# A change to a kernel

A Trainium2 kernel in raw Bass. Each change is traced through the code before it is run; then its result is given, and at the end why.

## The inputs

From the reference program:

~~~python
kernel_name = 'mk_gnn_ffn_d2_gnn_r8_1ed52c'
~~~

The reference program's inputs, by name, type and shape:

~~~text
x: float32 [6250, 256]
src: int32 [106250]
dst: int32 [106250]
edge_weight: float32 [106250]
L0_gnn_W6: float32 [256, 256]
L0_gnn_b6: float32 [256]
L0_gnn_W7: float32 [256, 256]
L0_gnn_b7: float32 [256]
L0_gnn_Wp: float32 [256, 256]
L0_gnn_bp: float32 [256]
L0_ffn_Wr: float32 [256, 8]
L0_ffn_br: float32 [8]
L0_ffn_W1: float32 [8, 256, 512]
L0_ffn_b1: float32 [8, 512]
L0_ffn_W2: float32 [8, 512, 256]
L0_ffn_b2: float32 [8, 256]
L0_ffn_gamma: float32 [256]
L0_ffn_beta: float32 [256]
L1_gnn_W1: float32 [256, 256]
L1_gnn_b1: float32 [256]
L1_gnn_W2: float32 [256, 256]
L1_gnn_b2: float32 [256]
L1_ffn_gate_w: float32 [256, 8]
L1_ffn_gate_b: float32 [8]
L1_ffn_w1: float32 [8, 256, 1024]
L1_ffn_b1: float32 [8, 1024]
L1_ffn_w2: float32 [8, 1024, 256]
L1_ffn_b2: float32 [8, 256]
~~~

## The kernel

This version passes the check below. Parts that the changes do not touch are left out, as marked.

~~~python
import concourse.bass as bass
from concourse import mybir
from contextlib import ExitStack
N = 6250
D = 256
NE = 106250
P = 128
NT = -(-N // P)
NP = NT * P
LAST = N - (NT - 1) * P
U = 7
RL = 4 * U
GROUPS = ((0, 2), (2, 4), (4, 5), (5, 6), (6, 7))
NI = NT // U
KC = D // P
ROW1 = D + 4
Q = 4
RS_ = 8
PX = (NT - 1) * D // (Q * ROW1)
ROUND = RS_ + PX
PXT = -(-PX * Q * ROW1 // D)
# ... lines 22 to 36 left out
BK = 4
EC = NB * P
E0, F0 = 8, 512
E1, F1 = 8, 1024
FC0, FC1 = F0 // P, F1 // P
CAP = -(-(5 * N) // (4 * E1))
RB = -(-CAP // P)
LASTR = CAP - (RB - 1) * P
HALF = (CAP + 1) // 2
DUMP = E1 * CAP
CLEAR = -(-DUMP // (16 * P))
GT = U * P
DG = D + E1
# ... lines 50 to 69 left out
def gnn_ffn(nc, x, src, dst, edge_weight, W6, b6, W7, b7, Wp, bp, Wr, br, W1a, b1a, W2a, b2a, gamma, beta,
# ... lines 71 to 77 left out
    tab1 = nc.dram_tensor("tab1", [NP, ROW1], f32).ap()
# ... lines 79 to 81 left out
    slots_x = nc.dram_tensor("slots_x", [DUMP + NP, ROW1], f32).ap()
# ... lines 83 to 87 left out
    with ctx:
# ... lines 89 to 92 left out
        X = sb("X", [P, NT * D])
        ACC = sb("ACC", [P, (NT + 1) * D])
# ... lines 95 to 99 left out
        XIN = sb("XIN", [P, U * D])
        XT = sb("XT", [P, U * D])
# ... lines 102 to 108 left out
        IDN = sb("IDN", [P, P])
# ... lines 110 to 129 left out
        IDB = sb("IDB", [P, 2 * RB], i32)
# ... lines 131 to 148 left out
        GWS = sb("GWS", [P, KC * E1])
        CNT = sb("CNT", [P, NT])
        FILL = sb("FILL", [P, ROW1])
        GBS = sb("GBS", [P, E1])
        GSUM = sb("GSUM", [P, E1])
        B1S = sb("B1S", [P, 2 * FC0])
        B1L = sb("B1L", [P, E1 * FC1])
        PSA = ctx.enter_context(nc.psum_tensor("PSA", [P, 8 * 512], f32))
        PS = [PSA[:, b * 512:(b + 1) * 512] for b in range(8)]
        def slot_t(u):
            return PS[u % BK][:, 0:D]
        def slot_o(u):
            return PS[BK + u % BK][:, 0:D]
# ... lines 162 to 174 left out
        ROWS = [WORK[:, j * ROW1:(j + 1) * ROW1] for j in range(RS_ * Q)]
        DEGO = WORK[:, 0:RS_ * Q * ROW1].rearrange("p (j w) -> p j w", w=ROW1)
        ROWS_X = [X[:, j * ROW1:(j + 1) * ROW1] for j in range(PX * Q)]
        DEGO_X = X[:, 0:PX * Q * ROW1].rearrange("p (j w) -> p j w", w=ROW1)
        DIB = WORK[:, RS_ * Q * ROW1:RS_ * Q * ROW1 + NPW]
        DIB_END = DIB[:, NP:NPW]
        DEGROW = DIB[0:2, :]
        assert RS_ * Q * ROW1 + NPW <= 14912
# ... lines 183 to 189 left out
        SELD, PLACES = PS[6][:, 0:Q * W], PS[7][:, 0:P]
# ... lines 191 to 201 left out
        HID = [XIN, XT]
# ... lines 203 to 206 left out
        XG = [WORK[:, RS_ * Q * ROW1 + k * D:RS_ * Q * ROW1 + (k + 1) * D] for k in range(2)]
        W1S = WORK[:, 0:2 * KC * F0]
        W2S = WORK[:, 2048:2048 + 2 * FC0 * D]
        XT0 = WORK[:, 4096:4096 + KC * GT]
        H0 = WORK[:, 5888:5888 + 2 * FC0 * GT]
        B2P = ACC[:, 0:2 * D]
        H1 = WORK[:, 0:FC1 * CAP]
        XT1 = WORK[:, 7824:7824 + KC * CAP]
        YS = WORK[:, 9780:9780 + 2 * RB * D]
        W1L = ACC[:, 0:2 * KC * F1]
        W2L = ACC[:, 4096:4096 + 2 * FC1 * D]
        RBF = ACC[:, 8192:8192 + 2 * RB * ROW1]
# ... lines 219 to 221 left out
        WGT = MV[:, 0:2 * RB]
        NX = NT * E1
# ... lines 224 to 227 left out
        NY = E1 * (NT + len(GROUPS))
# ... lines 229 to 232 left out
        RING = [WORK[:, u * ROW1:(u + 1) * ROW1] for u in range(RL)]
        RINGS = WORK[:, 0:RL * ROW1].rearrange("p (u d) -> p u d", d=ROW1)
        assert RL * ROW1 <= 8960
# ... lines 236 to 252 left out
        s_xin, s_xtp, s_xt = sem("tile_in"), sem("tile_transposed"), sem("transposed_tile_copied")
# ... lines 254 to 276 left out
        s_up, s_hid = sem("up_product"), sem("hidden_ready")
# ... lines 278 to 287 left out
        s_lw = [sem(f"expert_loaded_{k}") for k in range(2)]
        s_1t, s_1x, s_1u = sem("rows_transposed"), sem("rows_copied"), sem("up1_product")
        s_1h, s_1d, s_1y = sem("hidden1_ready"), sem("down1_product"), sem("y_taken")
# ... lines 291 to 297 left out
        NU = 2 * FC0 * 2
        NU1 = FC1 * 2
        PARTS = ((0, RB - 1, P), (RB - 1, RB, LASTR))
# ... lines 301 to 318 left out
        def by_expert(v):
            return v.rearrange("p (t e) -> p t e", e=E1)
# ... lines 321 to 333 left out
        def slot_f(t, n):
            return PS[8 - turned(n) + t % turned(n)][:, 0:D]
        def slot_p(t):
            return PS[t % BK][:, 0:D]
        def slot_6(t):
            return PS[t % 3][:, 0:DG]
        def slot_n(n):
            return PS[4 + n % 2][:, 0:D]
        def slot_g(n):
            return PS[6][:, n * E1:(n + 1) * E1]
        def gate_of(j):
            return PS[3]
        def counts_of(v, j):
            first, end = GROUPS[j]
            return v[:, E1 * (U * first + j):E1 * (U * end + j + 1)]
        def slots_of(v, j):
            return counts_of(v, j).rearrange("p (e s) -> p s e", e=E1)
# ... lines 351 to 356 left out
        def slot_d(t):
            return PS[3 + t % 3][:, 0:D]
        @block.sync
        def _(sp):
# ... lines 361 to 396 left out
            sp.dma_start(GBS[:, :], gate_b.rearrange("(a d) -> a d", a=1).to_broadcast([P, E1])).then_inc(s_par, 16)
# ... lines 398 to 406 left out
            sp.dma_start(tab1_v[:, :, D:ROW1], DOX[:, :].rearrange("p (h c) -> p h c", c=4)).then_inc(s_dost, 16)
            sp.wait_ge(s_const, 13)
            for k in range(CLEAR):
                sp.dma_start(slots_x[k * 16 * P:(k + 1) * 16 * P, :].rearrange("(t p) d -> p t d", p=P),
                             FILL[:, :].rearrange("p (a d) -> p a d", a=1).to_broadcast([P, 16, ROW1])).then_inc(s_zf, 16)
            with nc.allow_non_contiguous_dma(reason="8192 elements, once"):
                for e in range(E1):
                    sp.dma_start(B1L[:, e * FC1:(e + 1) * FC1], b1[e].rearrange("(f p) -> p f", p=P))\
# ... lines 415 to 433 left out
            for k, e in enumerate(chosen):
                sp.dma_start(W1S[:, k * KC * F0:(k + 1) * KC * F0].rearrange("p (k f) -> p k f", k=KC),
                             W1a[bass.ds(e, 1), :, :].rearrange("e (k p) f -> p (e k) f", p=P)).then_inc(s_fw, 16)
                with nc.allow_non_contiguous_dma(reason="512 elements, once"):
                    sp.dma_start(B1S[:, k * FC0:(k + 1) * FC0],
                                 b1a[bass.ds(e, 1), :].rearrange("e (f p) -> p (e f)", p=P)).then_inc(s_fw, 16)
            for k, e in enumerate(chosen):
                sp.dma_start(W2S[:, k * FC0 * D:(k + 1) * FC0 * D].rearrange("p (k f) -> p k f", k=FC0),
# ... lines 442 to 450 left out
            def load_expert(e):
                k = e % 2
                sp.dma_start(W1L[:, k * KC * F1:(k + 1) * KC * F1].rearrange("p (k f) -> p k f", k=KC),
                             w1[e].rearrange("(k p) f -> p k f", p=P)).then_inc(s_lw[k], 16)
                sp.dma_start(W2L[:, k * FC1 * D:(k + 1) * FC1 * D].rearrange("p (k f) -> p k f", k=FC1),
                             w2[e].rearrange("(k p) f -> p k f", p=P)).then_inc(s_lw[k], 16)
                sp.dma_start(B2L[k][:, :], b2[e:e + 1, :].to_broadcast([P, D])).then_inc(s_lw[k], 16)
# ... lines 458 to 469 left out
            for e in range(E1):
                k = e % 2
                if e >= 2:
                    sp.wait_ge(s_1y, RB * (e - 1))
                if e:
                    load_expert(e)
                for r0, r1, rows in PARTS:
                    sp.dma_start(RBF[0:rows, (k * RB + r0) * ROW1:(k * RB + r1) * ROW1]
                                 .rearrange("p (r d) -> p r d", d=ROW1),
                                 slots_x[e * CAP + r0 * P:e * CAP + (r1 - 1) * P + rows, :]
                                 .rearrange("(r p) d -> p r d", p=rows)).then_inc(s_lw[k], 16)
        @block.gpsimd
        def _(po):
            for tile, value in ((IDN, 0.0), (ONE, 1.0), (EPSL, EPS_LN), (EPSD, EPS_DEG), (ZERO, 0.0), (VALID, 1.0)):
                po.memset(tile[:, :], value).then_inc(s_const, 1)
            po.memset(FILL[:, 0:D], 0.0).then_inc(s_const, 1)
            po.memset(FILL[:, D:ROW1], float(N)).then_inc(s_const, 1)
# ... lines 487 to 489 left out
            po.affine_select(out=IDN[:, :], in_=IDN[:, :], compare_op=ALU.not_equal, fill=1.0, base=0,
# ... lines 491 to 495 left out
            def gather_edges(layer, tab, width):
                for g in range(NGR):
# ... lines 498 to 507 left out
                    for k, rows in enumerate(rows_of(layer, g)):
                        c = Q * g + k
                        po.indirect_dma_start(
                            out=rows[:, 0:width], out_offset=None, in_=tab[:, :],
# ... lines 512 to 553 left out
            gather_edges(0, tab1, ROW1)
            gather_wide(tab1, ROW1)
# ... lines 556 to 564 left out
            po.iota(E8I.bitcast(i32), pattern=[[0, NT], [1, E1]], base=0, channel_multiplier=0).then_inc(s_nid, 1)
# ... lines 566 to 574 left out
            def tokens(n):
                rows = min(P, CAP - n % RB * P)
                col = n // RB % 2 * RB + n % RB
                return rows, bass.IndirectOffsetOnAxis(ap=IDB[0:rows, col:col + 1].bitcast(u32), axis=0)
            po.wait_ge(s_by, 16 * NI)
            po.wait_ge(s_out, 16 * (NI + 1))
            for n in range(E1 * RB + BEHIND):
                if n < E1 * RB:
                    rows, which = tokens(n)
                    po.wait_ge(s_idb, n // RB + 1)
                    if n >= U:
                        po.wait_ge(s_sum, n - U + 1)
                    po.indirect_dma_start(out=XIN[0:rows, n % U * D:(n % U + 1) * D], out_offset=None,
                                          in_=before_y[:, :], in_offset=which).then_inc(s_xg[n % U], 16)
                if n >= BEHIND:
                    m = n - BEHIND
                    rows, which = tokens(m)
                    col = m // RB % 2 * RB + m % RB
                    po.wait_ge(s_sum, m + 1)
                    po.indirect_dma_start(out=out[:, :], out_offset=which, in_=YS[0:rows, col * D:(col + 1) * D],
                                          in_offset=None, bounds_check=N - 1, oob_is_err=False)\
                        .then_inc(s_ys[m // RB % 2], 16)
            for k in range(2):
                po.wait_ge(s_ys[k], 16 * RB * (E1 // 2))
        @block.tensor
        def _(pe):
# ... lines 601 to 603 left out
            for a, blk in enumerate((E_SF, E_DF, E_W)):
                for k in range(NB):
                    last = pe.transpose(PS[2 * a + k // 4][:, (k % 4) * P:(k % 4 + 1) * P], blk[:, k * P:(k + 1) * P],
                                        IDN[:, :])
                last.then_inc(s_et, 1)
            pe.wait_ge(s_es, 1)
            hsrc = PS[0][0:LOW, 0:HIGH]
# ... lines 611 to 625 left out
            for g in range(NGR):
                k, n = divmod(g, RS_)
# ... lines 628 to 631 left out
                last = degree_sums(PS[1 + k % 4][0:2, n * W:(n + 1) * W], EWO[:, 2 * Q * g:2 * Q * (g + 1)],
# ... lines 633 to 638 left out
            with pe.If(window_count(ENG.PE, NG) > 0):
                with pe.Fori(0, NGR) as g:
                    extra = window_count(ENG.PE, g)
                    with pe.If(extra > 0):
                        with pe.Fori(0, extra):
                            pe.wait_ge(s_dmx, pe.snap(wide))
                            degree_sums(PS[1][0:2, 0:W], EWX, SDG).then_inc(s_dpe, 1)
# ... lines 646 to 652 left out
            def product(chosen, tiles, h):
                for j, rows in enumerate(tiles):
                    last = pe.matmul(PS[h][:, 0:D], chosen[:, j * P:(j + 1) * P], rows[:, 0:D],
                                     start=(j == 0), stop=(j == Q - 1))
                return last
            def turn_node(n):
# ... lines 659 to 662 left out
                for c in range(KC):
                    rows = X[:, n * D + c * P:n * D + (c + 1) * P] if n < NT else \
                        WG[:, (n - NT) * DG + c * P:(n - NT) * DG + (c + 1) * P]
                    last = pe.transpose(slot_n(n)[:, c * P:(c + 1) * P], rows, IDN[:, :])
                last.then_inc(s_lt, 1)
            def gate_node(n):
                if n < NT + KC:
                    pe.wait_ge(s_lc, n + 1)
                for c in range(KC):
                    last = pe.matmul(slot_g(n), XG[n % 2][:, c * P:(c + 1) * P] if n < NT + KC else ONE[:, :],
                                     GWS[:, c * E1:(c + 1) * E1], start=(c == 0), stop=(c == KC - 1))
                last.then_inc(s_gate, 1)
            def gate_step(g):
                n, turn = divmod(g, 3)
# ... lines 677 to 689 left out
                        gate_step(g)
                with pe.If(window_count(ENG.PE, NG) > 0):
                    with pe.Fori(0, NGR) as g:
                        extra = window_count(ENG.PE, g)
                        with pe.If(extra > 0):
                            pe.wait_ge(s_rr, pe.snap(turn))
                            pe.nop()
                            pe.reg_add(turn, turn, 16 * Q)
                            with pe.Fori(0, extra):
                                pe.wait_ge(s_mx, pe.snap(more))
                                product(SELX, ROWS[0:Q], 0).then_inc(s_pe, 1)
                                pe.reg_add(more, more, 1)
                        pe.nop()
                    pe.nop()
                pe.wait_ge(s_sums, layer + 1)
            def turn_sums(t, n):
                if t >= turned(n):
                    pe.wait_ge(s_ft, NT * n + t - turned(n) + 1)
                for c in range(KC):
                    last = pe.transpose(slot_f(t, n)[:, c * P:(c + 1) * P], sums(t)[:, c * P:(c + 1) * P], IDN[:, :])
                last.then_inc(s_tt, 1)
            def tile_products(w, used, taken, n):
                for t in range(BK - 1):
                    turn_sums(t, n)
                for t in range(NT):
                    if t + BK - 1 < NT:
                        turn_sums(t + BK - 1, n)
                    pe.wait_ge(s_ft, NT * n + t + 1)
                    if t >= BK:
                        pe.wait_ge(taken, t - BK + 1)
                    for c in range(KC):
                        last = pe.matmul(slot_p(t), FT[t % BK][:, c * P:(c + 1) * P], w[:, c * D:(c + 1) * D],
                                         start=(c == 0), stop=(c == KC - 1))
                    last.then_inc(used, 1)
            pe.wait_ge(s_span, 1)
            sum_edges(0)
            tile_products(WA, s_u2, s_a2, 0)
            pe.wait_ge(s_a2, NT)
            sum_edges(1)
            def third_up(i):
                pe.wait_ge(s_ft, NT + U * (i + 1))
                for n in range(4 * i, 4 * i + 4):
                    hf, fo = n // 2 % 2, n % 2
                    if n >= 3:
                        pe.wait_ge(s_h7, n - 2)
                    for c in range(KC):
                        last = pe.matmul(PS[n % 3][:, 0:GT // 2], WB[:, c * D + fo * P:c * D + (fo + 1) * P],
                                         SFT[i % 2][:, c * GT + hf * (GT // 2):c * GT + (hf + 1) * (GT // 2)],
                                         start=(c == 0), stop=(c == KC - 1))
                    last.then_inc(s_u3, 1)
            def third_down(i):
                pe.wait_ge(s_h7, 4 * (i + 1))
                for u in range(U):
                    t = U * i + u
                    if t >= 3:
                        pe.wait_ge(s_a3, t - 3 + 1)
                    for c in range(KC):
                        last = pe.matmul(slot_d(t), H7T[i % 2][:, c * GT + u * P:c * GT + (u + 1) * P],
                                         WC[:, c * D:(c + 1) * D], start=(c == 0), stop=(c == KC - 1))
                    last.then_inc(s_d3, 1)
                    if i + 2 < NI:
                        turn_sums(t + 2 * U, 1)
            pe.wait_ge(s_w, 48)
            for t in range(2 * U):
                turn_sums(t, 1)
            third_up(0)
            for i in range(NI):
                if i + 1 < NI:
                    third_up(i + 1)
                third_down(i)
            pe.wait_ge(s_a3, NT)
            pe.wait_ge(s_run, 1)
            for c in range(KC):
                for k in range(2):
                    pe.matmul(PS[5][:, c:c + 1], RUN[k][:, c * P:(c + 1) * P], ONE[:, 0:1], start=(k == 0), stop=False)
                last = pe.matmul(PS[5][:, c:c + 1], ONE[:, :], NEG, start=False, stop=True)
            last.then_inc(s_tot, 1)
            pe.wait_ge(s_par, 144)
            pe.wait_ge(s_mean, 1)
            for c in range(KC):
# ... lines 770 to 785 stand in the diff
                    fe, hf = q // 2, q % 2
                    if q >= 4:
                        pe.wait_ge(s_hid, NU * i + q - 3)
                    for c in range(KC):
                        w = ((fe // FC0) * KC + c) * F0 + (fe % FC0) * P
                        last = pe.matmul(PS[q % 4][:, 0:GT // 2], W1S[:, w:w + P],
                                         XT0[:, c * GT + hf * (GT // 2):c * GT + (hf + 1) * (GT // 2)],
# ... lines 793 to 814 stand in the diff
                down_products(i)
            pe.wait_ge(s_od, NT)
            sum_edges(2)
            pe.wait_ge(s_w2, 64)
            tile_products(WA, s_u5, s_a5, 2)
            pe.wait_ge(s_a5, NT)
            sum_edges(3)
            def positions(j):
                a, b = 0, E1 * (U * (GROUPS[j][1] - GROUPS[j][0]) + 1)
                if j:
                    pe.wait_ge(s_pos, j)
                pe.wait_ge(s_oh, j + 1)
                pe.matmul(gate_of(j)[:, 256:256 + b - a], TRI[:, :], counts_of(OH, j), start=True, stop=False)
                pe.matmul(gate_of(j)[:, 256:256 + b - a], ONE[:, :], counts_of(CUM, j), start=False, stop=True)\
                    .then_inc(s_cum, 1)
            pe.wait_ge(s_lc, NT + KC + 4)
            for t in range(BK - 1):
                turn_sums(t, 3)
            for t in range(NT):
                if t + BK - 1 < NT:
                    turn_sums(t + BK - 1, 3)
                pe.wait_ge(s_ft, NT * 3 + t + 1)
                if t >= 3:
                    pe.wait_ge(s_a6, t - 2)
                for c in range(KC):
                    last = pe.matmul(slot_6(t), FT[t % BK][:, c * P:(c + 1) * P], WG[:, c * DG:(c + 1) * DG],
                                     start=(c == 0), stop=(c == KC - 1))
                last.then_inc(s_u6, 1)
                for j, (i0, i1) in enumerate(GROUPS):
                    if t == U * i1 + 3:
# ... lines 845 to 864 stand in the diff
                    if q >= 4:
                        pe.wait_ge(s_1h, NU1 * e + q - 3)
                    for c in range(KC):
                        w = (k * KC + c) * F1 + f * P
                        last = pe.matmul(PS[q % 4][:, 0:hn], W1L[:, w:w + P],
# ... lines 870 to 886 stand in the diff
            ac.wait_ge(s_pad, 4)
            ac.dma_start(X[:, 0:full * D].rearrange("p (t d) -> p t d", d=D),
                         x[0:full * P, :].rearrange("(t p) d -> p t d", p=P)).then_inc(s_x, 16)
            ac.dma_start(X[0:LAST, full * D:NT * D], x[full * P:N, :]).then_inc(s_x, 16)
            ac.wait_ge(s_const, 13)
            def deviation_of_batch(i, n):
                ac.wait_ge(s_vb, NI * n + i + 1)
                ac.activation(SD[:, U * i:U * (i + 1)].rearrange("p (t a) -> p t a", a=1),
                              MV[:, 2 * U * i:2 * U * (i + 1)].rearrange("p (t c) -> p t c", c=2)[:, :, 1:2],
                              ACT.Sqrt, bias=EPSL[:, :]).then_inc(s_sb, 1)
            def normalise_first(t):
                if t >= 2 * U and t % U == 0:
                    ac.wait_ge(s_stg, t - U)
                ac.activation(stage(t), X[:, t * D:(t + 1) * D], ACT.Identity, bias=NMR[:, t:t + 1],
                              scale=RS[:, t:t + 1]).then_inc(s_put, 1)
            for b in range(NBT):
                ac.wait_ge(s_hs, b + 1)
                if b >= 2:
                    ac.wait_ge(s_hp, b - 1)
                for j in range(HB - PB):
                    k, c = b % 2 * HB + j, HB * b + j
                    last = ac.activation(LOWW[:, k * LOW:(k + 1) * LOW], LO[:, k * LOW:(k + 1) * LOW], ACT.Copy,
                                         scale=EW[:, c:c + 1])
                last.then_inc(s_hw, 1)
                i, step = divmod(b - FIRST - LAP, LAP)
                if step == 0 and 0 <= i < NI:
                    deviation_of_batch(i, 0)
                i, step = divmod(b - FIRST - LAP - 4, LAP)
                if 0 <= i < NI and step < U:
                    if not step:
                        ac.wait_ge(s_nmx, i + 1)
                    normalise_first(U * i + step)
            ac.wait_ge(s_metad, 32)
            ac.wait_ge(s_hp, NBT)
            ac.activation(ACC[:, 3 * SET:(NT + 1) * D], ZERO[:, :].to_broadcast([P, (NT + 1) * D - 3 * SET]), ACT.Copy)\
                .then_inc(s_sz, 1)
            def roots(g):
                h = slice(Q * (g % 4), Q * (g % 4 + 1))
                ac.wait_ge(s_prd, g + 1)
                ac.activation(DRT[:, h], PRD[:, h], ACT.Sqrt, bias=EPSD[:, :]).then_inc(s_dr, 1)
            def scale_selection(g):
                ac.wait_ge(s_nm, g + 1)
                for j in range(Q):
                    part = SEL[g % NS][:, j * P:(j + 1) * P]
                    last = ac.activation(part, part, ACT.Copy, scale=NRM[:, Q * g + j:Q * g + j + 1])
                last.then_inc(s_scl, 1)
            def copy_turned(into, t, n):
                ac.wait_ge(s_tt, NT * n + t + 1)
                ac.activation(into, by_block(slot_f(t, n)), ACT.Copy).then_inc(s_ft, 1)
            for g in range(3):
                roots(g)
            for g in range(2):
                scale_selection(g)
            for g in range(NGR):
                if g + 3 < NGR:
                    roots(g + 3)
                if g + 2 < NGR:
                    scale_selection(g + 2)
            turn = ac.alloc_register("wide_turn")
            ac.reg_mov(turn, 1)
            with ac.If(window_count(ENG.Activation, NG) > 0):
                with ac.Fori(0, NGR) as g:
                    with ac.If(window_count(ENG.Activation, g) > 0):
                        ac.wait_ge(s_rp, ac.snap(turn))
                        ac.activation(DRT[:, 0:Q], PRD[:, 0:Q], ACT.Sqrt, bias=EPSD[:, :]).then_inc(s_rs, 1)
                        ac.reg_add(turn, turn, 1)
                    ac.nop()
                ac.nop()
            ac.wait_ge(s_cnt, 1)
            ac.activation(DINV[:, :], CNT[:, :], ACT.Sqrt).then_inc(s_root, 1)
            for m in range(NT + BK - 1):
                if m < NT:
                    if m >= BK:
                        ac.wait_ge(s_u2, m - BK + 1)
                    copy_turned(by_block(FT[m % BK]), m, 0)
                t = m - BK + 1
                if t < 0:
                    continue
                i = t // U
                ac.wait_ge(s_a2, t + 1)
# ... lines 967 to 977 left out
            for n in range(4 * NI):
# ... lines 979 to 982 left out
                ac.activation(H7T[i % 2][:, fo * GT + hf * (GT // 2):fo * GT + (hf + 1) * (GT // 2)],
                              PS[n % 3][:, 0:GT // 2], ACT.Relu, bias=B7C[:, fo:fo + 1]).then_inc(s_h7, 1)
# ... lines 985 to 996 left out
            def copy_rows(i):
                for u in range(U):
                    t = U * i + u
                    ac.wait_ge(s_xtp, t + 1)
                    ac.activation(by_block(XT0)[:, :, u * P:(u + 1) * P], by_block(slot_t(t)), ACT.Copy)\
                        .then_inc(s_xt, 1)
            def gelus(i):
                for q in range(NU):
                    fe, hf = q // 2, q % 2
                    ac.wait_ge(s_up, NU * i + q + 1)
                    ac.activation(H0[:, fe * GT + hf * (GT // 2):fe * GT + (hf + 1) * (GT // 2)],
                                  PS[q % 4][:, 0:GT // 2], ACT.Gelu, bias=B1S[:, fe:fe + 1]).then_inc(s_hid, 1)
# ... lines 1009 to 1028 left out
            def lengths(i):
                for u in range(U):
                    t = U * i + u
                    ac.wait_ge(s_a5, t + 1)
                    last = ac.activation(TU[:, u * D:(u + 1) * D], HID[i % 2][:, u * D:(u + 1) * D], ACT.Square,
# ... lines 1034 to 1037 left out
            def stage_scaled(i):
                ac.wait_ge(s_nrv, i + 1)
                for u in range(U):
                    t = U * i + u
                    ac.activation(sums(t), HID[i % 2][:, u * D:(u + 1) * D], ACT.Copy, scale=NRV[:, t:t + 1])\
# ... lines 1043 to 1061 left out
            def exponents(j):
                a, b = U * GROUPS[j][0] * E1, U * GROUPS[j][1] * E1
# ... lines 1064 to 1071 left out
            ac.activation(LG, PS[6][:, 0:NX], ACT.Copy).then_inc(s_lc, 1)
# ... lines 1073 to 1086 left out
            for e in range(E1):
                for r in range(RB):
                    ac.wait_ge(s_1t, RB * e + r + 1)
                    if e and r == 0:
                        ac.wait_ge(s_1u, NU1 * e)
                    rows = min(P, CAP - r * P)
                    ac.activation(by_block(XT1)[:, :, r * P:r * P + rows],
                                  by_block(PS[r % BK][:, 0:D])[:, :, 0:rows], ACT.Copy)\
                        .then_inc(s_1x, 1)
                if e:
                    ac.wait_ge(s_1d, RB * e)
                else:
                    ac.wait_ge(s_b1, 16 * E1)
                for q in range(NU1):
                    f, h0, hn = q // 2, (q % 2) * HALF, (HALF, CAP - HALF)[q % 2]
                    ac.wait_ge(s_1u, NU1 * e + q + 1)
                    ac.activation(H1[:, f * CAP + h0:f * CAP + h0 + hn],
                                  PS[q % 4][:, 0:hn], ACT.Relu, bias=B1L[:, e * FC1 + f:e * FC1 + f + 1])\
                        .then_inc(s_1h, 1)
        @block.vector
        def _(ve):
# ... lines 1108 to 1139 left out
            for a, (into, n) in enumerate(((SRC, 1), (DST, 2), (EW, 3))):
                ve.wait_ge(s_et, n)
                ve.tensor_copy(into[:, 0:4 * P], PS[2 * a][:, :])
                last = ve.tensor_copy(into[:, 4 * P:NB * P], PS[2 * a + 1][:, 0:(NB - 4) * P])
# ... lines 1144 to 1179 left out
            for b in range(NBT):
# ... lines 1181 to 1194 left out
                i, turn = divmod(b - FIRST - LAP - 2, LAP)
# ... lines 1196 to 1198 left out
            ve.tensor_copy(DOX[:, :].rearrange("p (h c) -> p h c", c=4)[:, :, 0:1],
                           PS[0][0:LOW, 0:HIGH].rearrange("p (h a) -> p h a", a=1)).then_inc(s_deg, 1)
# ... lines 1201 to 1273 left out
            def add_half(h, upper, spot):
                half = slice(P // 2, P) if upper else slice(0, P // 2)
                rows = ACC[half, bass.ds(spot, D)]
                return ve.tensor_tensor(rows, rows, PS[h][half, 0:D], ALU.add)
# ... lines 1278 to 1429 left out
            def wide_degrees():
                with ve.If(window_count(ENG.DVE, NG) > 0):
                    with ve.Fori(0, NGR) as g:
                        extra = window_count(ENG.DVE, g)
                        with ve.If(extra > 0):
# ... lines 1435 to 1437 left out
                            with ve.Fori(0, extra) as e:
# ... lines 1439 to 1443 left out
                                chained(add_degrees(PS[1][0:2, 0:W], a_node(base + W * e + W)))
# ... lines 1445 to 1449 left out
            for g in range(NGR):
                k, n = divmod(g, RS_)
# ... lines 1452 to 1456 left out
                add_degrees(PS[1 + k % 4][0:2, n * W:(n + 1) * W], window_of(g)).then_inc(s_da, 1)
# ... lines 1458 to 1524 left out
            for t in range(NT):
                i, u = divmod(t, U)
# ... lines 1527 to 1555 left out
            ve.tensor_scalar(MNT[:, :], PS[5][:, 0:KC], 1.0 / N, None, ALU.mult).then_inc(s_mean, 1)
# ... lines 1557 to 1570 left out
            step(ve.tensor_tensor(row(16, E0), PS[6][0:1, 0:E0], row(8, E0), ALU.add))
# ... lines 1572 to 1577 left out
            step(ve.tensor_scalar(row(72, E0), row(64, E0), float(CAP), 1.0, ALU.mult, ALU.min))
# ... lines 1579 to 1597 left out
            def feed(i):
                for u in range(U):
                    t = U * i + u
                    ve.tensor_scalar(slot(HID[i % 2], u), X[:, t * D:(t + 1) * D], MV[:, 2 * t:2 * t + 1],
                                     RS[:, t:t + 1], ALU.subtract, ALU.mult).then_inc(s_xin, 1)
# ... lines 1603 to 1611 left out
            step(ve.tensor_copy(WAB[:, :], PS[7][:, 0:2]))
            settle()
            ve.wait_ge(s_fl, 64)
            for k in range(2):
                w2s = W2S[:, k * FC0 * D:(k + 1) * FC0 * D]
# ... lines 1617 to 1622 left out
            def add_biases(i):
                ve.wait_ge(s_xtp, U * (i + 1))
                y, x7 = (v.rearrange("p (u d) -> p u d", d=D) for v in (HID[i % 2][:, :], X[:, U * i * D:U * (i + 1) * D]))
# ... lines 1626 to 1629 left out
            def take(i, u0, u1):
                for u in range(u0, u1):
                    t = U * i + u
                    y = slot(HID[i % 2], u)
# ... lines 1634 to 1640 left out
            def finish(i, n, u0, u1):
                ve.wait_ge(s_d7, n)
                step(ve.reciprocal(R7[:, u0:u1], NR7[:, u0:u1]))
                for u in range(u0, u1):
                    y = slot(HID[i % 2], u)
# ... lines 1646 to 1648 left out
                for u in range(u0, u1):
                    x_t = X[:, (U * i + u) * D:(U * i + u + 1) * D]
                    last = ve.scalar_tensor_tensor(x_t, slot(HID[i % 2], u), R7[:, u:u + 1], x_t, ALU.mult, ALU.add)
# ... lines 1652 to 1702 left out
            def hidden(t):
# ... lines 1704 to 1707 left out
                ve.scalar_tensor_tensor(slot(HID[i % 2], u), slot_p(t), DINV[:, t:t + 1], BA[:, :],
# ... lines 1709 to 1727 left out
            def prepare_gating(g):
# ... lines 1729 to 1737 left out
                for k in range(2):
                    ends = RESET[k][:, 0:E1 * (U * (k + 1) + 1)].rearrange("p (e s) -> p s e", e=E1)[:, 0:1, :]
                    step(ve.memset(ends, 0.0))
                settle()
                step(ve.tensor_scalar(PA, E8, -1.0, float(E1), ALU.mult, ALU.add))
# ... lines 1743 to 1747 left out
            def by_tile(v, t0, t1):
                return v[:, t0 * E1:t1 * E1].rearrange("p (t e) -> p t e", e=E1)
            def spread(v, t0, t1):
                return v[:, t0:t1].rearrange("p (t a) -> p t a", a=1).to_broadcast([P, t1 - t0, E1])
            def choose(j):
# ... lines 1753 to 1755 left out
                sums_8, bias_8 = (v[:, :].rearrange("p (a e) -> p a e", a=1).to_broadcast([P, t1 - t0, E1])
# ... lines 1757 to 1773 left out
                step(ve.tensor_scalar(IXF[:, t0:t1], IXF[:, t0:t1], -1.0, float(E1), ALU.mult, ALU.add))
# ... lines 1775 to 1780 left out
                ve.tensor_tensor_scan(counts_of(CUM, j), RESET[(t1 - t0) // U - 1][:, 0:E1 * (t1 - t0 + 1)],
                                      counts_of(OH, j), 0.0, ALU.mult, ALU.add).then_inc(s_oh, 1)
            def place_tokens(j):
# ... lines 1784 to 1789 left out
                ve.tensor_tensor(counts_of(CU, j), gate_of(j)[:, 256:256 + E1 * (t1 - t0 + 1)],
# ... lines 1791 to 1798 left out
                step(ve.tensor_scalar(KEP[:, tk], POS[:, tk], float(CAP), None, ALU.is_le))
                step(ve.scalar_tensor_tensor(SLT[:, tk], IXF[:, tk], float(CAP), POS[:, tk], ALU.mult, ALU.add))
# ... lines 1801 to 1827 left out
            for t in range(NT):
                i, u = divmod(t, U)
# ... lines 1830 to 1832 left out
                x_t, lg_t = X[:, t * D:(t + 1) * D], LG[:, t * E1:(t + 1) * E1]
# ... lines 1834 to 1857 left out
            def tokens_of(e):
                k = e % 2
                ve.wait_ge(s_lw[k], 80 * (e // 2 + 1))
                if e >= 2:
                    ve.wait_ge(s_ys[k], 16 * RB * (e // 2))
                blocks = RBF[:, k * RB * ROW1:(k + 1) * RB * ROW1].rearrange("p (r d) -> p r d", d=ROW1)
                for into, c in ((IDB, D), (WGT, D + 1)):
                    col = into[:, k * RB:(k + 1) * RB].rearrange("p (r a) -> p r a", a=1)
                    for r0, r1, rows in PARTS:
                        last = ve.tensor_copy(col[0:rows, r0:r1, :], blocks[0:rows, r0:r1, c:c + 1])
                last.then_inc(s_idb, 1)
            for e in range(E1):
                k = e % 2
                tokens_of(e)
                for r in range(RB):
                    n = e * RB + r
                    rows, col = min(P, CAP - r * P), k * RB + r
                    y, v, c, o = (a[0:rows] for a in (YS[:, col * D:(col + 1) * D], YV[n % 2], YC[n % 2], YE[n % 2]))
                    ve.wait_ge(s_1d, n + 1)
                    ve.tensor_tensor(y, PS[BK + r % BK][0:rows, 0:D], B2L[k][0:rows, :], ALU.add).then_inc(s_1y, 1)
                    ve.wait_ge(s_idb, e + 1)
                    ve.wait_ge(s_1y, n + 1)
                    step(ve.tensor_scalar(v, y, WGT[0:rows, col:col + 1], None, ALU.mult))
# ... lines 1881 to 1883 left out
                    step(ve.tensor_scalar(YM[0:rows], v, 0.0, 0.0, ALU.mult, ALU.is_equal))
# ... lines 1885 to 1887 left out
                    step(ve.copy_predicated(c, YM[0:rows], v))
                    settle()
                    ve.wait_ge(s_xg[n % U], 16 * (n // U + 1))
                    ve.tensor_tensor(y, XIN[0:rows, n % U * D:(n % U + 1) * D], c, ALU.add).then_inc(s_sum, 1)
# ... lines 1892 to 1910 left out
~~~

## The check

Each version is built for the chip and then run in the instruction-level simulator with its race detector on. The run must end, and the outputs must be finite and agree with the reference within bounds. A version can fail by a data race, a semaphore race, a deadlock, NaN or inf, wrong values, a read of memory that it has not written, or a refusal by the build. The simulator fills memory that was never written with NaN and refuses most reads of bytes that still belong to an earlier tile. The race detector takes semaphore waits and drains, with what follows from them, as order. Queue order serves between TensorE's matmuls and transposes, except in the row-tile case below; on another engine it does not order a compute instruction's write after an earlier compute instruction's read, whatever the distance. It also counts as data races, when nothing orders them, two engines on one PSUM bank and 32-partition quadrant, reads included; two matmuls from different row tiles of one tiling mode into one bank and quadrant; and two Pool instructions in which different Q7 cores both read or both write the same 16 partitions, the cores being counted from each operand's start partition. A wait on an engine's compute instruction covers its earlier compute instructions. Most reads of SBUF or PSUM bytes last written under another tensor's name are refused, padding included.

## Change 1, to the kernel above

~~~diff
--- before.py
+++ after.py
@@ -770,16 +770,15 @@
                 last = pe.matmul(PS[6][0:1, 0:E0], MNT[:, c:c + 1], WRS[:, c * E0:(c + 1) * E0],
                                  start=(c == 0), stop=(c == KC - 1))
             last.then_inc(s_rl, 1)
-            def turn_rows(i):
-                for u in range(U):
-                    t = U * i + u
-                    pe.wait_ge(s_xin, t + 1)
-                    if t >= BK:
-                        pe.wait_ge(s_xt, t - BK + 1)
-                    for c in range(KC):
-                        last = pe.transpose(slot_t(t)[:, c * P:(c + 1) * P],
-                                            HID[i % 2][:, u * D + c * P:u * D + (c + 1) * P], IDN[:, :])
-                    last.then_inc(s_xtp, 1)
+            def turn_row(t):
+                i, u = divmod(t, U)
+                pe.wait_ge(s_xin, t + 1)
+                if t >= BK:
+                    pe.wait_ge(s_xt, t - BK + 1)
+                for c in range(KC):
+                    last = pe.transpose(slot_t(t)[:, c * P:(c + 1) * P],
+                                        HID[i % 2][:, u * D + c * P:u * D + (c + 1) * P], IDN[:, :])
+                last.then_inc(s_xtp, 1)
             def up_products(i):
                 pe.wait_ge(s_xt, U * (i + 1))
                 for q in range(NU):
@@ -793,22 +792,28 @@
                                          start=(c == 0), stop=(c == KC - 1))
                     last.then_inc(s_up, 1)
             def down_products(i):
-                pe.wait_ge(s_hid, NU * (i + 1))
+                pe.wait_ge(s_hid, NU * (i + 1) - 2)
                 for u in range(U):
                     t = U * i + u
+                    if u == 1:
+                        pe.wait_ge(s_hid, NU * (i + 1))
                     if t >= BK:
                         pe.wait_ge(s_od, t - BK + 1)
                     for fe in range(2 * FC0):
+                        if not u and fe == 2 * FC0 - 1:
+                            pe.wait_ge(s_hid, NU * (i + 1) - 1)
                         last = pe.matmul(slot_o(t), H0[:, fe * GT + u * P:fe * GT + (u + 1) * P],
                                          W2S[:, fe * D:(fe + 1) * D], start=(fe == 0), stop=(fe == 2 * FC0 - 1))
                     last.then_inc(s_mm, 1)
-            turn_rows(0)
+                    for v in range(u + 1 if u else 0, min(u + 2, U)):
+                        if i + 1 < NI:
+                            turn_row(U * (i + 1) + v)
+            for t in range(U):
+                turn_row(t)
             pe.wait_ge(s_wab, 1)
             pe.matmul(PS[7][:, 0:2], ONE[0:1, :], SM[0:1, 120:122], start=True, stop=True).then_inc(s_wabp, 1)
             pe.wait_ge(s_fw, 64)
             for i in range(NI):
-                if i:
-                    turn_rows(i)
                 up_products(i)
                 if not i:
                     pe.wait_ge(s_fws, 1)
@@ -845,20 +850,20 @@
                         positions(j)
             positions(len(GROUPS) - 1)
             pe.wait_ge(s_a6, NT)
+            def turn_block(e, r):
+                k, rows = e % 2, min(P, CAP - r * P)
+                if r >= BK:
+                    pe.wait_ge(s_1x, RB * e + r - BK + 1)
+                for c in range(KC):
+                    last = pe.transpose(PS[r % BK][:, c * P:c * P + rows],
+                                        RBF[0:rows, (k * RB + r) * ROW1 + c * P:(k * RB + r) * ROW1 + (c + 1) * P],
+                                        IDN[0:rows, 0:rows])
+                last.then_inc(s_1t, 1)
+            pe.wait_ge(s_lw[0], 80)
+            for r in range(RB):
+                turn_block(0, r)
             for e in range(E1):
                 k = e % 2
-                pe.wait_ge(s_lw[k], 80 * (e // 2 + 1))
-                if e:
-                    pe.wait_ge(s_1h, NU1 * e)
-                for r in range(RB):
-                    rows = min(P, CAP - r * P)
-                    if r >= BK:
-                        pe.wait_ge(s_1x, RB * e + r - BK + 1)
-                    for c in range(KC):
-                        last = pe.transpose(PS[r % BK][:, c * P:c * P + rows],
-                                            RBF[0:rows, (k * RB + r) * ROW1 + c * P:(k * RB + r) * ROW1 + (c + 1) * P],
-                                            IDN[0:rows, 0:rows])
-                    last.then_inc(s_1t, 1)
                 pe.wait_ge(s_1x, RB * (e + 1))
                 for q in range(NU1):
                     f, h0, hn = q // 2, (q % 2) * HALF, (HALF, CAP - HALF)[q % 2]
@@ -870,17 +875,26 @@
                                          XT1[:, c * CAP + h0:c * CAP + h0 + hn],
                                          start=(c == 0), stop=(c == KC - 1))
                     last.then_inc(s_1u, 1)
-                pe.wait_ge(s_1h, NU1 * (e + 1))
+                pe.wait_ge(s_1h, NU1 * (e + 1) - 2)
                 for r in range(RB):
                     rows = min(P, CAP - r * P)
+                    if r == 1:
+                        pe.wait_ge(s_1h, NU1 * (e + 1))
                     if e or r >= BK:
                         pe.wait_ge(s_1y, RB * e + r - BK + 1)
                     for f in range(FC1):
+                        if not r and f == FC1 - 1:
+                            pe.wait_ge(s_1h, NU1 * (e + 1) - 1)
                         last = pe.matmul(PS[BK + r % BK][0:rows, 0:D],
                                          H1[:, f * CAP + r * P:f * CAP + r * P + rows],
                                          W2L[:, (k * FC1 + f) * D:(k * FC1 + f + 1) * D],
                                          start=(f == 0), stop=(f == FC1 - 1))
                     last.then_inc(s_1d, 1)
+                    if not r and e + 1 < E1:
+                        pe.wait_ge(s_lw[1 - k], 80 * ((e + 1) // 2 + 1))
+                    for v in range(r + 1 if r else 0, min(r + 2, RB)):
+                        if e + 1 < E1:
+                            turn_block(e + 1, v)
         @block.scalar
         def _(ac):
             full = NT - 1
~~~

### Trace

1. The hunks in order.
   - Hunk 1: `turn_rows(i)` becomes `turn_row(t)`. It touches `slot_t(t)` (banks 0 to 3), `HID`, `s_xin`, `s_xt` and `s_xtp`.
   - Hunk 2: `down_products(i)` starts on `s_hid` at two below full, takes the last two counts later, and issues `turn_row` for batch i+1 between its products. `turn_rows(i)` leaves the loop. It touches `H0`, banks 4 to 7 and banks 0 to 3.
   - Hunk 3: the block transposes of expert e become `turn_block(e, r)`. The loop-head waits on `s_lw[k]` and `s_1h` go, and expert 0 is turned before the loop.
   - Hunk 4: expert e's down products wait for `s_1h` in three stages and issue `turn_block(e + 1, v)`, with a wait on `s_lw[1 - k]`. It touches `H1`, `RBF` and banks 0 to 7.

2. Constants. NT = 49, NI = 7, KC = 2, FC0 = 4, so NU = 16. FC1 = 8, so NU1 = 16. CAP = 977, RB = 8, last block 81 rows, HALF = 489, GT = 896 and GT // 2 = 448.

3. Is `H0` ready for the early down product? Gelu q writes fe = q // 2, hf = q % 2. Block u = 0 reads columns 0 to 127 of each fe, which is hf = 0, hence even q. Products fe = 0 to 6 need q up to 12, a count of 13, and the first wait gives 16(i+1) - 2, i.e. 14 in the batch. Product fe = 7 needs q = 14, a count of 15, and `pe.wait_ge(s_hid, NU * (i + 1) - 1)` stands before it. From u = 1 on, the full 16 is awaited. The `H0` data are covered.

4. Which transposes go out and when? `range(u + 1 if u else 0, min(u + 2, U))` gives v = 0, 1 at u = 0; v = 2 at u = 1; v = 6 at u = 5; and nothing at u = 6. Each of seven appears once and ascending. At i = 6 none is issued. Together with the initial seven, `s_xtp` reaches 49, the same total as before.

5. Do the two transposes at u = 0 land in banks that ScalarE has finished with? At that point PE has waited only for `s_hid` = 16(i+1) - 1, so gelu q = 15 may still be running. Gelu q = 15 reads `PS[q % 4][:, 0:GT // 2]`, which is bank 3, columns 0 to 447. The transpose writes `PS[u % BK]` with t passed as the argument.
   - i = 0: t = 7 and 8, banks 3 and 0. Bank 3 meets the gelu.
   - i = 1: t = 14 and 15, banks 2 and 3. The second meets it.
   - i = 2: banks 1 and 2. i = 3: banks 0 and 1. Neither meets it.
   - i = 4: t = 35, bank 3 meets it. i = 5: t = 43, bank 3 meets it.

6. Could another wait order t = 7 after that gelu? `turn_row(7)` waits `s_xt >= 4`, which are copies of batch 0 made before its gelus. It waits `s_xin >= 8`, incremented by VectorE's `feed(1)`, which reads `X`, `MV` and `RS` and writes `HID[1]`. Its operands do not depend on a gelu. The batch 0 down product for u = 0 has t = 0 and takes no `s_od` wait. The full count, `if u == 1: pe.wait_ge(s_hid, NU * (i + 1))`, comes on PE only after both transposes. The calls of `feed` are in left-out lines, so a wait there cannot be excluded. If `feed(1)` came behind `take(0, ...)` for all seven tiles, PE would wait for VectorE and VectorE for `s_mm`, which would be a deadlock instead. Two `HID` buffers suggest an early feed, leaving the gelu unordered.

7. The access itself: the transpose writes bank 3, columns 0 to 255, on 128 partitions, while ScalarE's read covers the same bytes. The Trainium skill's PSUM page says that two engines on one bank and quadrant at once raise a collision, which is not arbitrated. Nothing printed orders the write after the read, so this is also a plain write-after-read race. Before the change, `down_products` waited for all 16 gelus and all seven products preceded `turn_rows`.

8. The rest of the first layer. For t = 8, bank 0 was last read by q = 12, covered by the count 15. For t = 11, `s_xt >= 8` means that the copy of t = 7 is done; ScalarE makes it after its batch 0 gelus if it follows the order of `copy_rows` and `gelus`, and those need no further PE work. The overwritten `XT0` was read by up products that the gelus waited for. `H0` is rewritten by gelus that wait for `s_up` of the next batch, issued after all down products; by the skill's TensorE page, matmuls complete in program order. `up_products(i + 1)` waits for all seven copies before writing bank 0. These hold.

9. Expert layer, `H1`. Block r = 0 reads columns 0 to 127, in the first half (489). f = 0 to 6 need q = 12, and the count is 14. f = 7 needs q = 14, and the count is 15. Block r = 1 has the full count; block 3 straddles column 489 and is past it. Covered.

10. Expert layer, banks. `turn_block(e + 1, 0)` and `(e + 1, 1)` write `PS[r % BK]`, banks 0 and 1 for every expert, whose last readers were relus q = 12 and 13. v = 2 and 3 follow the full wait. v = 4 waits for `s_1x >= 8(e+1) + 1`, the copy of block 0 of e + 1, issued by ScalarE after expert e's relus. The block index restarts at zero here, unlike t in step 5, and so the same interleaving is sound.

11. Expert layer, loads and progress. The expert 1 wait is `s_lw[1] >= 80`: three loads plus two parts, 5 × 16. At e = 1, `s_lw[0] >= 160` needs SP past `s_1y >= 8`, all of expert 0, whose down products are already issued. At e = 6, expert 7 needs `s_lw[1] >= 320` and SP past `s_1y >= 48`, experts 0 to 5, also issued. VectorE's `s_ys` and `s_xg` waits need GpSimd and no later PE instruction, as far as printed. `XT1` is guarded by `ac.wait_ge(s_1u, NU1 * e)` and `H1` by `ac.wait_ge(s_1d, RB * e)`. The last block's transpose uses 81 rows and `IDN[0:81, 0:81]`, operands the code had already.

12. Weighing. The expert half closes throughout. The first layer has an early transpose of tile 7 into bank 3 beside the gelu q = 15 reading bank 3, with no printed wait between them, and it recurs at tiles 15, 35 and 43. A deadlock ranks second, since it would need `feed(1)` to stand behind takes in unseen lines. Passing needs an unseen chain through `s_xin`. The forecast is a data race between TensorE and ScalarE on PSUM bank 3, met first in batch 0.

Verdict before the run: it fails with a data race (chance of passing: 10 in 100).

### Result

The version failed with a data race.

~~~text
PsumBankConflict: PSUM bank conflict (core 0): Activation READ(PSA) and the earlier PE WRITE(PSA) both use PSUM bank 3, partitions 0-31, and nothing orders them: the earlier instruction is PE instruction #3862 and engine Activation is only synchronized with PE instructions through #3852.
Prior Instruction I-18509 :  PE Matmult out=[dt.float32@PSA_set+1664:[[4096, 128], [1, 128]]] in=[dt.float32@IDN_set:[[128, 128], [1, 128]], dt.float32@XT_set+128:[[1792, 128], [1, 128]]] start_tensor_calc=True stop_tensor_calc=True is_transpose=True tile_size=(128, 128) tile_position=(0, 0)  update:S[tile_transposed]++1
Current Instruction I-26981 : ACT Activation wait:S[up_product]>=16 out=[dt.float32@WORK_set+12608:[[14912, 128], [1, 448]]] in=[dt.float32@PSA_set+1536:[[4096, 128], [1, 448]], dt.float32@B1S_set+7:[[8, 128], [1, 1]], 1, 0] func=ActivationFunctionType.Gelu  update:S[hidden_ready]++1
~~~

## Trying a fix

Step 5 found this fault. The message's PE write at `PSA` + 1664 from `XT` + 128 is tile 7's second transpose, in bank 3; its Activation read at 1536, writing `WORK` + 12608 (5888 + 7 × 896 + 448), is gelu q = 15. A repair must await all `NU` gelus before the transposes at u = 0.

~~~diff
--- before.py
+++ after.py
@@ -796,6 +796,4 @@
                 for u in range(U):
                     t = U * i + u
-                    if u == 1:
-                        pe.wait_ge(s_hid, NU * (i + 1))
                     if t >= BK:
                         pe.wait_ge(s_od, t - BK + 1)
@@ -806,4 +804,6 @@
                                          W2S[:, fe * D:(fe + 1) * D], start=(fe == 0), stop=(fe == 2 * FC0 - 1))
                     last.then_inc(s_mm, 1)
+                    if not u:
+                        pe.wait_ge(s_hid, NU * (i + 1))
                     for v in range(u + 1 if u else 0, min(u + 2, U)):
                         if i + 1 < NI:
~~~

The full count now precedes tiles 7, 15, 35 and 43 in bank 3 and still precedes the down product of u = 1. The early product of u = 0 stays. The moved wait adds no cycle, since its gelus need only up products already issued. The expert half writes banks 0 and 1 early, clear of relu q = 15. The left-out `feed` calls of later batches remain the main risk, likely small since tile 7's transpose already ran. Chance of passing: 85 in 100.

The patched version passed the check.

The run confirms that the moved wait cures the race in the simulator; the patched version was not run on a chip. "A repair must await all `NU` gelus before the transposes at u = 0" is too strong: only the bank 3 transposes need it, and batches 2 and 3 have none there. The patch keeps every transpose at u = 0 behind gelu q = 15, those into other banks included. The early down product stays. No other printed place needs mending.

## Why change 1 failed

The change let the transposes of tiles 7, 15, 35 and 43 into bank 3 after a count one short of full, while gelu q = 15 may still have to read that bank. The check counts two engines on one PSUM bank and quadrant with nothing between them as a race, and the skill's PSUM page calls such accesses at one time a collision. Before the change, `down_products` awaited all `NU` gelus before `turn_rows`. A chip would be harmed (not run): that page says that a collision is not arbitrated and colliding reads mostly get wrong data. A transpose landing first also replaces the up product that the gelu needs.

The trace in hindsight. The forecast was right, and for the reported cause. Steps 5 and 6 decided it, and they hold as far as printed. Step 6 rested on left-out lines: the placing of `feed` was a guess from "Two `HID` buffers". The result settles it for batch 0, since the transpose of tile 7 ran before the gelu was known complete. The conditional deadlock of step 6, ranked second in step 12, did not occur there, and the patched version does not have it, since it ran to its end.

To carry over. When TensorE work for the next batch is moved ahead under a wait short of the full count, compute the PSUM bank of each moved write and of every reader still outstanding. An index that runs on across batches changes bank from batch to batch where the batch length is no multiple of the bank count (`t % BK`, seven tiles and four banks), while one restarting at zero does not.
